# First version of a batched cross-attention layer with split float32r projections, stacked score matmuls, and a hand-synchronised five-engine pipeline

A Trainium2 kernel in raw Bass, reviewed for correctness before it was run.

## The reference

~~~python
import numpy as np
import jax
import jax.numpy as jnp
def _softmax(x, axis=-1):
    return jax.nn.softmax(x, axis=axis)
def _gelu(x):
    return jax.nn.gelu(x, approximate=True)
def _silu(x):
    return jax.nn.silu(x)
def _sigmoid(x):
    return jax.nn.sigmoid(x)
def _layernorm(x, axis=-1, eps=1e-05):
    m = jnp.mean(x, axis=axis, keepdims=True)
    v = jnp.var(x, axis=axis, keepdims=True)
    return (x - m) / jnp.sqrt(v + eps)
def _scatter_add(tgt, idx, src, axis=0):
    return tgt.at[idx].add(src)
def _segment_sum(src, seg, n):
    return jax.ops.segment_sum(src, seg, n)
kernel_name = 'mk_xattn_seq_d1_seqx_r4_0bd340'
def setup_inputs(seed: int=0):
    np.random.seed(seed)
    _w = jnp.asarray
    def _rec_inputs():
        import jax
        import jax.numpy as jnp
        _rk = jax.random.key(seed)
        x = -0.0002928 + 1 * jax.random.normal(jax.random.fold_in(_rk, 1), (8, 112, 256), jnp.float32)
        _lenS = 112 - jax.random.randint(jax.random.fold_in(_rk, 7), (8,), 0, max(1, 112 // 4) + 1, jnp.int32)
        _lenS2 = 375 - jax.random.randint(jax.random.fold_in(_rk, 8), (8,), 0, max(1, 375 // 4) + 1, jnp.int32)
        _ctx_1024P = jax.random.normal(jax.random.fold_in(_rk, 11), (8, 16, 256), jnp.float32)
        _ctx_1024c = jax.random.dirichlet(jax.random.fold_in(_rk, 511), 0.3 * jnp.ones((16,), jnp.float32), (8, 375))
        _ctx_1024t = jnp.einsum('bsk,bkd->bsd', _ctx_1024c, _ctx_1024P)
        _ctx_1024t = _ctx_1024t * jax.lax.rsqrt(jnp.mean(jnp.square(_ctx_1024t)) + 1e-12) * 0.953939
        ctx_1024 = -1.39393e-06 + 0.999914 * (_ctx_1024t + 0.3 * jax.random.normal(jax.random.fold_in(_rk, 611), (8, 375, 256), jnp.float32))
        return (x, ctx_1024)
    x, ctx_1024 = _rec_inputs()
    def _L0_xattn_setup():
        import jax, jax.numpy as jnp
        import numpy as np
        D_MODEL = 256
        N_HEADS = 16
        D_K = D_MODEL // N_HEADS
        LN_EPS = 1e-05
        def _attention(query, key_value, W_qkv, b_qkv, W_o, b_o, ln_gamma, ln_beta):
            B, Sq, _ = query.shape
            Skv = key_value.shape[1]
            Wq, Wk, Wv = (W_qkv[:D_MODEL], W_qkv[D_MODEL:2 * D_MODEL], W_qkv[2 * D_MODEL:])
            bq, bk, bv = (b_qkv[:D_MODEL], b_qkv[D_MODEL:2 * D_MODEL], b_qkv[2 * D_MODEL:])
            Q = (query @ Wq.T + bq).reshape(B, Sq, N_HEADS, D_K).transpose(0, 2, 1, 3)
            K = (key_value @ Wk.T + bk).reshape(B, Skv, N_HEADS, D_K).transpose(0, 2, 1, 3)
            V = (key_value @ Wv.T + bv).reshape(B, Skv, N_HEADS, D_K).transpose(0, 2, 1, 3)
            scores = jnp.einsum('bhqd,bhkd->bhqk', Q.astype(jnp.float32), K.astype(jnp.float32))
            scores = scores / np.sqrt(D_K)
            attn = jax.nn.softmax(scores, axis=-1)
            context = jnp.einsum('bhqk,bhkd->bhqd', attn, V.astype(jnp.float32)).astype(query.dtype)
            context = context.transpose(0, 2, 1, 3).reshape(B, Sq, D_MODEL)
            output = context @ W_o.T + b_o
            x = output + query
            mu = jnp.mean(x, axis=-1, keepdims=True)
            var = jnp.mean(jnp.square(x - mu), axis=-1, keepdims=True)
            return (x - mu) / jnp.sqrt(var + LN_EPS) * ln_gamma + ln_beta
        key = jax.random.key(seed)
        ks = jax.random.split(key, 8)
        B, Sq, Skv = (2, 512, 512)
        scale = 1.0 / np.sqrt(D_MODEL)
        return {'query': jax.random.normal(ks[0], (B, Sq, D_MODEL), dtype=jnp.float32), 'key_value': jax.random.normal(ks[1], (B, Skv, D_MODEL), dtype=jnp.float32), 'W_qkv': jax.random.normal(ks[2], (3 * D_MODEL, D_MODEL), dtype=jnp.float32) * scale, 'b_qkv': jax.random.normal(ks[3], (3 * D_MODEL,), dtype=jnp.float32) * 0.01, 'W_o': jax.random.normal(ks[4], (D_MODEL, D_MODEL), dtype=jnp.float32) * scale, 'b_o': jax.random.normal(ks[5], (D_MODEL,), dtype=jnp.float32) * 0.01, 'ln_gamma': jnp.ones((D_MODEL,), dtype=jnp.float32), 'ln_beta': jnp.zeros((D_MODEL,), dtype=jnp.float32)}
    _L0_xattn_all = _L0_xattn_setup()
    _L0_xattn_in = {k: v for k, v in _L0_xattn_all.items() if k in ('W_qkv', 'b_qkv', 'W_o', 'b_o', 'ln_gamma', 'ln_beta')}
    del _L0_xattn_all
    return {'x': x, 'ctx_1024': ctx_1024, 'L0_xattn_W_qkv': _L0_xattn_in['W_qkv'], 'L0_xattn_b_qkv': _L0_xattn_in['b_qkv'], 'L0_xattn_W_o': _L0_xattn_in['W_o'], 'L0_xattn_b_o': _L0_xattn_in['b_o'], 'L0_xattn_ln_gamma': _L0_xattn_in['ln_gamma'], 'L0_xattn_ln_beta': _L0_xattn_in['ln_beta']}
def reference(x, ctx_1024, L0_xattn_W_qkv, L0_xattn_b_qkv, L0_xattn_W_o, L0_xattn_b_o, L0_xattn_ln_gamma, L0_xattn_ln_beta):
    import jax
    import jax.numpy as jnp
    def _L0_xattn_ref(query, key_value, W_qkv, b_qkv, W_o, b_o, ln_gamma, ln_beta):
        import jax, jax.numpy as jnp
        import numpy as np
        D_MODEL = 256
        N_HEADS = 16
        D_K = D_MODEL // N_HEADS
        LN_EPS = 1e-05
        def _attention(query, key_value, W_qkv, b_qkv, W_o, b_o, ln_gamma, ln_beta):
            B, Sq, _ = query.shape
            Skv = key_value.shape[1]
            Wq, Wk, Wv = (W_qkv[:D_MODEL], W_qkv[D_MODEL:2 * D_MODEL], W_qkv[2 * D_MODEL:])
            bq, bk, bv = (b_qkv[:D_MODEL], b_qkv[D_MODEL:2 * D_MODEL], b_qkv[2 * D_MODEL:])
            Q = (query @ Wq.T + bq).reshape(B, Sq, N_HEADS, D_K).transpose(0, 2, 1, 3)
            K = (key_value @ Wk.T + bk).reshape(B, Skv, N_HEADS, D_K).transpose(0, 2, 1, 3)
            V = (key_value @ Wv.T + bv).reshape(B, Skv, N_HEADS, D_K).transpose(0, 2, 1, 3)
            scores = jnp.einsum('bhqd,bhkd->bhqk', Q.astype(jnp.float32), K.astype(jnp.float32))
            scores = scores / np.sqrt(D_K)
            attn = jax.nn.softmax(scores, axis=-1)
            context = jnp.einsum('bhqk,bhkd->bhqd', attn, V.astype(jnp.float32)).astype(query.dtype)
            context = context.transpose(0, 2, 1, 3).reshape(B, Sq, D_MODEL)
            output = context @ W_o.T + b_o
            x = output + query
            mu = jnp.mean(x, axis=-1, keepdims=True)
            var = jnp.mean(jnp.square(x - mu), axis=-1, keepdims=True)
            return (x - mu) / jnp.sqrt(var + LN_EPS) * ln_gamma + ln_beta
        return _attention(query, key_value, W_qkv, b_qkv, W_o, b_o, ln_gamma, ln_beta)
    x = _L0_xattn_ref(x, ctx_1024, L0_xattn_W_qkv, L0_xattn_b_qkv, L0_xattn_W_o, L0_xattn_b_o, L0_xattn_ln_gamma, L0_xattn_ln_beta)
    return x
_drawn_inputs = setup_inputs
def setup_inputs(seed=0):
    import zlib
    import numpy as np
    out = dict(_drawn_inputs(seed))
    spreads = {'L0_xattn_ln_gamma': (1.0, 0.2), 'L0_xattn_ln_beta': (0.0, 0.1)}
    factors = {'L0_xattn_b_qkv': 6.502, 'L0_xattn_b_o': 6.178}
    for name, (base, spread) in spreads.items():
        noise = np.random.default_rng([zlib.crc32(name.encode()), seed]).standard_normal(out[name].shape)
        drawn = base * np.exp(spread * noise) if base else spread * noise
        out[name] = jnp.asarray(drawn.astype(out[name].dtype))
    for name, factor in factors.items():
        out[name] = (out[name] * factor).astype(out[name].dtype)
    return out
~~~

## The kernel

A first version; none has passed the check yet.

The kernel computes 16-head cross-attention, output projection, residual and layer norm for eight batches in raw Bass. Operands are split into float32r high and low parts, and three cross products recover near-fp32 accuracy. Q and K are restacked through DRAM so that one 128-row matmul holds two heads, with two extra rows adding the negated row maximum. Batch i's exponentials and value matmuls overlap the maxima for batch i+1, the K projections for batch i+2, and the layer norm of batch i-1, all ordered by semaphores.

~~~python
from contextlib import ExitStack
import numpy as np
import concourse.bass as bass
from concourse import mybir
F32 = mybir.dt.float32
F32R = mybir.dt.float32r
ACT = mybir.ActivationFunctionType
ALU = mybir.AluOpType
AX_X = mybir.AxisListType.X
B, Q, KV, D, H, DK = 8, 112, 375, 256, 16, 16
EPS = 1e-5
PART = 128
EC = D // PART
NC = 3
KC = KV // NC
KVP = KV + 1
NP = H // 2
NG = H // 4
UNITS = NG * NC
GB = 4
QG = GB * Q
VW = DK + 1
SLOT = 16
KROW = NP * KVP
QROW = NP * QG
PRODUCTS = ((0, 0), (0, 1), (1, 0))
M0_JOBS = [("Q", 0, 0), ("K", 0, 0), ("V", 0, 0), ("K", 1, 0), ("Q", 1, 0), ("MT", 0)]
M1_JOBS = [("Q", 0, 1), ("K", 0, 1), ("V", 0, 1), ("K", 1, 1), ("Q", 1, 1), ("BIAS",)]
for _i in range(B + 1):
    if _i + 2 < B:
        M0_JOBS.append(("K", _i + 2, 0))
        M1_JOBS.append(("K", _i + 2, 1))
    if _i + 1 < B:
        M0_JOBS.append(("V", _i + 1, 0))
        M1_JOBS.append(("V", _i + 1, 1))
    if _i >= 1:
        M0_JOBS.append(("OT", _i - 1))
        M1_JOBS.append(("ONT", _i - 1))
        M1_JOBS.append(("OUT", _i - 1))
    if _i + 1 < B:
        M0_JOBS.append(("MT", _i + 1))
def build(nc, x_nat, xT, ctxT, wT, woT, b_cols, bv_cols, b_o, gamma, beta, out):
    q_dram = nc.dram_tensor("q_scratch", (2, 2, 2 * SLOT, QROW), F32, kind="Internal").ap()
    k_dram = nc.dram_tensor("k_scratch", (B, 2, 2 * SLOT, KROW), F32, kind="Internal").ap()
    ctx = ExitStack()
    with ctx:
        def sb(name, shape, dt=F32):
            return ctx.enter_context(nc.sbuf_tensor(name, shape, dt))
        def sem(name):
            return ctx.enter_context(nc.semaphore(name))
        pw = sb("pw", [PART, 4 * GB * Q])
        w_raw = pw[:, 0:EC * 3 * D].rearrange("p (e n) -> p e n", e=EC)
        p_tile = pw[:, :].rearrange("p (r j q) -> p r j q", r=4, j=4)
        w_hl = [sb(f"w_hl{s}", [PART, EC, 3 * D], F32R) for s in range(2)]
        wo = sb("wo", [PART, EC, D])
        x_raw = sb("x_raw", [PART, EC, B * Q])
        k_stack = [sb(f"k_stack{i}", [PART, NP, KVP], F32R) for i in range(2)]
        xk = sb("xk", [PART, 2 * EC * B * Q], F32R)
        x_hl = xk[:, :].rearrange("p (s e n) -> p s e n", s=2, e=EC)
        k_stack.append(xk[:, 0:KROW].rearrange("p (a n) -> p a n", a=NP))
        c_raw = [sb(f"c_raw{i}", [PART, EC, KVP]) for i in range(2)]
        c_hl = [sb(f"c_hl{i}", [PART, 2, EC, KVP], F32R) for i in range(3)]
        k_hl = [sb(f"k_hl{i}", [PART, 2, 2, KVP], F32R) for i in range(2)]
        q_hl = sb("q_hl", [PART, 2, 2, QG], F32R)
        q_stack = sb("q_stack", [PART, 2, NP, GB, 2 * PART], F32R)
        v_sb = [sb(f"v_sb{i}", [PART, NC, H, VW]) for i in range(2)]
        ident = sb("ident", [PART, PART])
        xb = sb("xb", [Q, B, D])
        bqk = sb("bqk", [PART, 4])
        bv = sb("bv", [PART, EC])
        bv_rows = sb("bv_rows", [PART, EC, Q])
        bo_rows = sb("bo_rows", [Q, D])
        g_rows = sb("g_rows", [Q, D])
        be_rows = sb("be_rows", [Q, D])
        mx = [sb(f"mx{i}", [Q, 2, NP]) for i in range(2)]
        neg_m_hi = [sb(f"neg_m_hi{i}", [Q, 2, NP], F32R) for i in range(2)]
        neg_m = [sb(f"neg_m{i}", [Q, 2, 2, NP]) for i in range(2)]
        shift = [sb(f"shift{i}", [2 * 2 * NP, Q], F32R) for i in range(2)]
        o_raw = [sb(f"o_raw{i}", [PART, NG * Q]) for i in range(2)]
        rden = sb("rden", [Q, H, 1])
        o_norm = [sb(f"o_norm{i}", [Q, H, DK]) for i in range(2)]
        o_normT = [sb(f"o_normT{i}", [PART, EC, Q]) for i in range(2)]
        z = [sb(f"z{i}", [Q, D]) for i in range(2)]
        stats = sb("stats", [Q, 6])
        mv = [sb(f"mv{i}", [Q, 2]) for i in range(2)]
        var_eps = sb("var_eps", [Q, 1])
        minus_half = sb("minus_half", [Q, 1])
        rstd = sb("rstd", [Q, 1])
        y = [sb(f"y{i}", [Q, D]) for i in range(2)]
        yo = [sb(f"yo{i}", [Q, D]) for i in range(2)]
        def bank(name):
            return ctx.enter_context(nc.psum_tensor(name, [PART, 512], F32))
        st_bank = [bank(f"st_bank{i}") for i in range(2)]
        mx_bank = [bank(f"mx_bank{i}") for i in range(2)]
        pv_bank = [bank(f"pv_bank{i}") for i in range(2)]
        m_bank = [bank(f"m_bank{i}") for i in range(2)]
        w_in, x_in, bqk_in, const_in = sem("w_in"), sem("x_in"), sem("bqk_in"), sem("const_in")
        c_in = [sem(f"c_in{i}") for i in range(2)]
        q_written, k_written = sem("q_written"), sem("k_written")
        q_in = [sem(f"q_in{g}") for g in range(2)]
        k_in = [sem(f"k_in{i}") for i in range(3)]
        shift_in = [sem(f"shift_in{i}") for i in range(2)]
        stored = [sem(f"stored{i}") for i in range(2)]
        w_hi, w_lo, x_hi, x_lo = sem("w_hi"), sem("w_lo"), sem("x_hi"), sem("x_lo")
        c_hi, c_lo, c_pad = sem("c_hi"), sem("c_lo"), sem("c_pad")
        ident_clear, ident_ready = sem("ident_clear"), sem("ident_ready")
        ones_ready, pv_clear = sem("ones_ready"), sem("pv_clear")
        q_clear = [sem(f"q_clear{g}") for g in range(2)]
        v_ones, bv_ready = sem("v_ones"), sem("bv_ready")
        m_full = [sem(f"m_full{i}") for i in range(2)]
        q_hi, q_lo, k_hi, k_lo = sem("q_hi"), sem("q_lo"), sem("k_hi"), sem("k_lo")
        v_ready = sem("v_ready")
        max_full, max_read = sem("max_full"), sem("max_read")
        neg_hi, neg_ready, shift_ready = sem("neg_hi"), sem("neg_ready"), sem("shift_ready")
        st_full, exp_done, pv_done = sem("st_full"), sem("exp_done"), sem("pv_done")
        o_raw_ready, rden_ready = sem("o_raw_ready"), sem("rden_ready")
        o_norm_ready, o_normT_ready = sem("o_norm_ready"), sem("o_normT_ready")
        bias_ready, xb_ready = sem("bias_ready"), sem("xb_ready")
        z_ready, stats_ready, mv_ready = sem("z_ready"), sem("stats_ready"), sem("mv_ready")
        half_ready, var_ready = sem("half_ready"), sem("var_ready")
        rstd_ready, y_ready, y_scaled, yo_ready = sem("rstd_ready"), sem("y_ready"), sem("y_scaled"), sem("yo_ready")
        CONSTS = 6
        def m_job(*job):
            m = 0 if job in M0_JOBS else 1
            return m, (M0_JOBS, M1_JOBS)[m].index(job)
        last_read = {
            "Q": lambda g, t: (q_lo, 2 * g + t + 1),
            "K": lambda b, t: (k_lo, 2 * b + t + 1),
            "V": lambda b, n: (v_ready, 2 * b + n + 1),
            "BIAS": lambda: (bias_ready, 1),
            "MT": lambda b: (shift_ready, b + 1),
            "OT": lambda b: (o_norm_ready, b + 1),
            "ONT": lambda b: (o_normT_ready, b + 1),
            "OUT": lambda b: (z_ready, b + 1),
        }
        def wait_full(eng, *job):
            m, n = m_job(*job)
            eng.wait_ge(m_full[m], n + 1)
            return m_bank[m]
        block = ctx.enter_context(nc.Block())
        @block.sync
        def _(sp):
            wsrc = wT.rearrange("(e p) n -> p e n", p=PART)
            sp.dma_start(x_raw[:, :, :], xT.rearrange("(e p) n -> p e n", p=PART)).then_inc(x_in, 16)
            sp.dma_start(w_raw, wsrc).then_inc(w_in, 16)
            csrc = ctxT.rearrange("(e p) b n -> p e b n", p=PART)
            def load_context(b):
                if b >= 2:
                    sp.wait_ge(c_lo, b - 1)
                sp.dma_start(c_raw[b % 2][:, :, 0:KV], csrc[:, :, b, :]).then_inc(c_in[b % 2], 16)
            sp.dma_start(bqk[:, :], b_cols).then_inc(bqk_in, 16)
            load_context(0)
            load_context(1)
            sp.dma_start(bv[:, :], bv_cols).then_inc(const_in, 16)
            sp.dma_start(wo[:, :, :], woT.rearrange("(e p) n -> p e n", p=PART)).then_inc(const_in, 16)
            sp.dma_start(xb[:, :, :], x_nat.rearrange("b q d -> q b d")).then_inc(const_in, 16)
            sp.dma_start(bo_rows[:, :], b_o.partition_broadcast(Q)).then_inc(const_in, 16)
            sp.dma_start(g_rows[:, :], gamma.partition_broadcast(Q)).then_inc(const_in, 16)
            sp.dma_start(be_rows[:, :], beta.partition_broadcast(Q)).then_inc(const_in, 16)
            def stack_q(g):
                sp.wait_ge(q_hi, 2 * g + 2)
                sp.wait_ge(q_lo, 2 * g + 2)
                sp.dma_start(q_dram[g].rearrange("s (r4) (p n) -> (r4 p) s n", p=4),
                             q_hl[:, :, :, :].rearrange("r s t n -> r s (t n)").bitcast(F32)).then_inc(q_written, 16)
                sp.wait_ge(q_written, 16 * (g + 1))
                sp.wait_ge(q_clear[g], 2 - g)
                for side in range(2):
                    for slot, part in enumerate((0, 0, 1)):
                        row = 64 * side + SLOT * slot
                        sp.dma_start(
                            q_stack[row:row + SLOT, g, :, :, side * PART:side * PART + Q]
                            .rearrange("d a b q -> d (a b) q").bitcast(F32),
                            q_dram[g, part, side * SLOT:(side + 1) * SLOT, :]
                            .rearrange("d (ab q) -> d ab q", q=Q)).then_inc(q_in[g], 16)
            def stack_k(b):
                sp.wait_ge(k_hi, 2 * b + 2)
                sp.wait_ge(k_lo, 2 * b + 2)
                sp.dma_start(k_dram[b].rearrange("s (r4) (p n) -> (r4 p) s n", p=4),
                             k_hl[b % 2][:, :, :, :].rearrange("r s t n -> r s (t n)").bitcast(F32)).then_inc(k_written, 16)
                sp.wait_ge(k_written, 16 * (b + 1))
                if b >= 3:
                    sp.wait_ge(st_full, UNITS * (b - 2))
                sp.wait_ge(ones_ready, min(b, 2) + 1)
                for side in range(2):
                    row = 64 * side
                    flat = k_stack[b % 3][row:row + 3 * SLOT, :, :].rearrange("r a n -> r (a n)").bitcast(F32)
                    src = k_dram[b, :, side * SLOT:(side + 1) * SLOT, :]
                    sp.dma_start(flat[0:2 * SLOT, :], src).then_inc(k_in[b % 3], 16)
                    sp.dma_start(flat[2 * SLOT:3 * SLOT, :], src[0]).then_inc(k_in[b % 3], 16)
            def stack_shift(b):
                sp.wait_ge(shift_ready, b + 1)
                for side in range(2):
                    row = 64 * side + 3 * SLOT
                    sp.dma_start(q_stack[row:row + 2, b // GB, :, b % GB, side * PART:side * PART + Q]
                                 .bitcast(F32),
                                 shift[b % 2][2 * NP * side:2 * NP * (side + 1), :].bitcast(F32)).then_inc(shift_in[b % 2], 16)
            def store(b):
                sp.wait_ge(yo_ready, b + 1)
                sp.dma_start(out[b], yo[b % 2][:, :]).then_inc(stored[b % 2], 16)
            load_context(2)
            stack_q(0)
            stack_k(0)
            stack_k(1)
            stack_q(1)
            stack_shift(0)
            for i in range(B):
                if i + 3 < B:
                    load_context(i + 3)
                if i + 2 < B:
                    stack_k(i + 2)
                if i + 1 < B:
                    stack_shift(i + 1)
                if i >= 1:
                    store(i - 1)
            store(B - 1)
            for i in range(2):
                sp.wait_ge(stored[i], 16 * (B // 2))
        @block.gpsimd
        def _(pool):
            nc.gpsimd.memset(q_stack[:, 0, 0:NP // 2, :, :].bitcast(F32), 0.0).then_inc(q_clear[0], 1)
            nc.gpsimd.memset(k_stack[0][:, :, :].bitcast(F32), 1.0).then_inc(ones_ready, 1)
            nc.gpsimd.memset(ident[:, :], 0.0).then_inc(ident_clear, 1)
            pool.wait_ge(ident_clear, 1)
            nc.gpsimd.affine_select(out=ident[:, :], in_=ident[:, :], compare_op=ALU.not_equal, fill=1.0,
                                    base=0, pattern=[[-1, PART]], channel_multiplier=1).then_inc(ident_ready, 1)
            def context_lo(b):
                pool.wait_ge(c_hi, b + 1)
                nc.gpsimd.tensor_tensor(c_hl[b % 3][:, 1, :, :], c_raw[b % 2][:, :, :],
                                        c_hl[b % 3][:, 0, :, :].bitcast(F32), op=ALU.subtract).then_inc(c_lo, 1)
            context_lo(0)
            nc.gpsimd.memset(k_stack[1][:, :, :].bitcast(F32), 1.0).then_inc(ones_ready, 1)
            context_lo(1)
            nc.gpsimd.memset(q_stack[:, 1, :, :, :].bitcast(F32), 0.0).then_inc(q_clear[1], 1)
            context_lo(2)
            for t in range(2):
                wait_full(pool, "Q", 1, t)
            nc.gpsimd.memset(k_stack[2].bitcast(F32), 1.0).then_inc(ones_ready, 1)
            pool.wait_ge(bias_ready, 1)
            for b in range(B):
                nc.gpsimd.tensor_tensor(xb[:, b, :], xb[:, b, :], bo_rows[:, :], op=ALU.add).then_inc(xb_ready, 1)
            nc.gpsimd.memset(minus_half[:, :], -0.5).then_inc(half_ready, 1)
            pool.wait_ge(half_ready, 1)
            def inverse_deviation(b):
                pool.wait_ge(mv_ready, b + 1)
                if b >= 1:
                    pool.wait_ge(y_ready, b)
                nc.gpsimd.tensor_scalar(var_eps[:, :], mv[b % 2][:, 1:2], EPS, None,
                                        op0=ALU.add).then_inc(var_ready, 1)
                pool.wait_ge(var_ready, b + 1)
                nc.gpsimd.tensor_tensor(rstd[:, :], var_eps[:, :], minus_half[:, :],
                                        op=ALU.pow).then_inc(rstd_ready, 1)
            def scale_rows(b):
                pool.wait_ge(y_ready, b + 1)
                if b >= 2:
                    pool.wait_ge(stored[b % 2], 16 * (b // 2))
                nc.gpsimd.tensor_tensor(yo[b % 2][:, :], y[b % 2][:, :], g_rows[:, :],
                                        op=ALU.mult).then_inc(y_scaled, 1)
                pool.wait_ge(y_scaled, b + 1)
                nc.gpsimd.tensor_tensor(yo[b % 2][:, :], yo[b % 2][:, :], be_rows[:, :],
                                        op=ALU.add).then_inc(yo_ready, 1)
            for i in range(B + 1):
                if i + 3 < B:
                    context_lo(i + 3)
                if i >= 1:
                    inverse_deviation(i - 1)
                    scale_rows(i - 1)
        @block.scalar
        def _(act):
            act.wait_ge(x_in, 16)
            nc.scalar.copy(x_hl[:, 0, :, :], x_raw[:, :, :]).then_inc(x_hi, 1)
            act.wait_ge(w_in, 16)
            nc.scalar.copy(w_hl[0][:, :, :], w_raw).then_inc(w_hi, 1)
            act.wait_ge(bqk_in, 16)
            def q_hi_part(g, t):
                src = wait_full(act, "Q", g, t)
                if g == 1:
                    act.wait_ge(q_written, 16)
                nc.scalar.activation(q_hl[:, 0, t, :], src[:, 0:QG], ACT.Identity,
                                     bias=bqk[:, t:t + 1]).then_inc(q_hi, 1)
            def k_hi_part(b, t):
                src = wait_full(act, "K", b, t)
                if b >= 2:
                    act.wait_ge(k_written, 16 * (b - 1))
                nc.scalar.activation(k_hl[b % 2][:, 0, t, :], src[:, 0:KVP], ACT.Identity,
                                     bias=bqk[:, 2 + t:3 + t]).then_inc(k_hi, 1)
            def v_part(b, n):
                src = wait_full(act, "V", b, n)
                if b >= 2:
                    act.wait_ge(pv_done, UNITS * (b - 1))
                else:
                    act.wait_ge(v_ones, b + 1)
                c0, chunks = (0, 2) if n == 0 else (2, 1)
                nc.scalar.copy(v_sb[b % 2][0:KC, c0:c0 + chunks, :, 0:DK],
                               src[0:KC, 0:chunks * D].rearrange("p (c h d) -> p c h d", c=chunks, h=H)
                               ).then_inc(v_ready, 1)
            q_hi_part(0, 0)
            q_hi_part(0, 1)
            k_hi_part(0, 0)
            k_hi_part(0, 1)
            v_part(0, 0)
            v_part(0, 1)
            k_hi_part(1, 0)
            k_hi_part(1, 1)
            q_hi_part(1, 0)
            q_hi_part(1, 1)
            act.wait_ge(w_lo, 1)
            def take_o(b):
                act.wait_ge(pv_done, UNITS * (b + 1))
                if b >= 2:
                    m, n = m_job("OT", b - 2)
                    act.wait_ge(m_full[m], n + 1)
                nc.scalar.copy(o_raw[b % 2][:, :], pv_bank[b % 2][:, 0:NG * Q]).then_inc(o_raw_ready, 1)
            def take_o_norm_t(b):
                src = wait_full(act, "ONT", b)
                nc.scalar.copy(o_normT[b % 2][:, :, :],
                               src[:, 0:EC * Q].rearrange("p (k q) -> p k q", k=EC)).then_inc(o_normT_ready, 1)
            for i in range(B):
                for u in range(UNITS):
                    n = UNITS * i + u
                    act.wait_ge(st_full, n + 1)
                    if n >= 4:
                        act.wait_ge(pv_done, n - 3)
                    nc.scalar.activation(
                        p_tile[0:KC, n % 4, :, :],
                        st_bank[n % 2][0:KC, :].rearrange("p (j q) -> p j q", j=4)[:, :, 0:Q],
                        ACT.Exp, scale=float(DK) ** -0.5).then_inc(exp_done, 1)
                    if u < 2 and i + 2 < B:
                        k_hi_part(i + 2, u)
                    if u == 1 and i >= 1:
                        take_o(i - 1)
                    if u in (2, 4) and i + 1 < B:
                        v_part(i + 1, u // 2 - 1)
                    if u == 5 and i >= 1:
                        take_o_norm_t(i - 1)
            take_o(B - 1)
            take_o_norm_t(B - 1)
        @block.vector
        def _(dve):
            nc.vector.memset(q_stack[:, 0, NP // 2:NP, :, :].bitcast(F32), 0.0).then_inc(q_clear[0], 1)
            for i in range(2):
                nc.vector.memset(c_raw[i][:, :, KV:KVP], 0.0).then_inc(c_pad, 1)
                nc.vector.memset(pv_bank[i][:, :], 0.0).then_inc(pv_clear, 1)
                nc.vector.memset(v_sb[i][:, :, :, DK:VW], 1.0).then_inc(v_ones, 1)
            def context_hi(b):
                dve.wait_ge(c_in[b % 2], 16 * (b // 2 + 1))
                if b >= 3:
                    m, n = m_job("V", b - 3, 1)
                    dve.wait_ge(m_full[m], n + 1)
                if b < 2:
                    dve.wait_ge(c_pad, b + 1)
                nc.vector.tensor_copy(c_hl[b % 3][:, 0, :, :], c_raw[b % 2][:, :, :]).then_inc(c_hi, 1)
            dve.wait_ge(x_hi, 1)
            nc.vector.tensor_tensor(x_hl[:, 1, :, :], x_raw[:, :, :], x_hl[:, 0, :, :].bitcast(F32),
                                    op=ALU.subtract).then_inc(x_lo, 1)
            context_hi(0)
            dve.wait_ge(w_hi, 1)
            nc.vector.tensor_tensor(w_hl[1][:, :, :], w_raw, w_hl[0][:, :, :].bitcast(F32),
                                    op=ALU.subtract).then_inc(w_lo, 1)
            context_hi(1)
            dve.wait_ge(bqk_in, 16)
            def q_lo_part(g, t):
                m, _ = m_job("Q", g, t)
                dve.wait_ge(q_hi, 2 * g + t + 1)
                nc.vector.scalar_tensor_tensor(
                    out=q_hl[:, 1, t, :], in0=m_bank[m][:, 0:QG], scalar=bqk[:, t:t + 1],
                    in1=q_hl[:, 0, t, :].bitcast(F32), op0=ALU.add, op1=ALU.subtract).then_inc(q_lo, 1)
            def k_lo_part(b, t):
                m, _ = m_job("K", b, t)
                dve.wait_ge(k_hi, 2 * b + t + 1)
                nc.vector.scalar_tensor_tensor(
                    out=k_hl[b % 2][:, 1, t, :], in0=m_bank[m][:, 0:KVP], scalar=bqk[:, 2 + t:3 + t],
                    in1=k_hl[b % 2][:, 0, t, :].bitcast(F32), op0=ALU.add, op1=ALU.subtract).then_inc(k_lo, 1)
            q_lo_part(0, 0)
            q_lo_part(0, 1)
            k_lo_part(0, 0)
            k_lo_part(0, 1)
            k_lo_part(1, 0)
            k_lo_part(1, 1)
            q_lo_part(1, 0)
            q_lo_part(1, 1)
            context_hi(2)
            dve.wait_ge(const_in, 16 * CONSTS)
            for e in range(EC):
                last = nc.vector.tensor_copy(bv_rows[:, e, :], bv[:, e:e + 1].to_broadcast([PART, Q]))
            last.then_inc(bv_ready, 1)
            src = wait_full(dve, "BIAS")
            nc.vector.tensor_tensor(bo_rows[:, :], src[0:Q, 0:D], bo_rows[:, :], op=ALU.add).then_inc(bias_ready, 1)
            def head_max(b, h):
                n = H * b + h
                dve.wait_ge(max_full, n + 1)
                nc.vector.tensor_reduce(mx[b % 2][:, h % 2, h // 2:h // 2 + 1], mx_bank[n % 2][0:Q, 0:KV],
                                        axis=AX_X, op=ALU.max).then_inc(max_read, 1)
            def negate(b):
                dve.wait_ge(max_read, H * (b + 1))
                nc.vector.tensor_scalar(neg_m_hi[b % 2][:, :, :], mx[b % 2][:, :, :], -1.0, None,
                                        op0=ALU.mult).then_inc(neg_hi, 1)
                dve.wait_ge(neg_hi, 2 * b + 1)
                nc.vector.tensor_copy(neg_m[b % 2][:, :, 0, :],
                                      neg_m_hi[b % 2][:, :, :].bitcast(F32)).then_inc(neg_hi, 1)
                nc.vector.scalar_tensor_tensor(
                    out=neg_m[b % 2][:, :, 1, :], in0=mx[b % 2][:, :, :], scalar=-1.0,
                    in1=neg_m_hi[b % 2][:, :, :].bitcast(F32), op0=ALU.mult, op1=ALU.subtract
                ).then_inc(neg_ready, 1)
            def take_shift(b):
                src = wait_full(dve, "MT", b)
                if b >= 2:
                    dve.wait_ge(shift_in[b % 2], 32 * (b // 2))
                nc.vector.tensor_copy(shift[b % 2][:, :], src[0:2 * 2 * NP, 0:Q]).then_inc(shift_ready, 1)
            def normalise(b):
                src = wait_full(dve, "OT", b)[0:Q, :].rearrange("p (h c) -> p h c", h=H)
                nc.vector.reciprocal(rden[:, :, :], src[:, :, DK:VW]).then_inc(rden_ready, 1)
                dve.wait_ge(rden_ready, b + 1)
                nc.vector.tensor_tensor(o_norm[b % 2][:, :, :], src[:, :, 0:DK],
                                        rden[:, :, :].to_broadcast([Q, H, DK]), op=ALU.mult
                                        ).then_inc(o_norm_ready, 1)
            def layer_norm(b):
                src = wait_full(dve, "OUT", b)
                dve.wait_ge(xb_ready, b + 1)
                nc.vector.tensor_tensor(z[b % 2][:, :], src[0:Q, D:2 * D], xb[:, b, :], op=ALU.add).then_inc(z_ready, 1)
                dve.wait_ge(z_ready, b + 1)
                nc.vector.bn_stats(stats[:, :], z[b % 2][:, :]).then_inc(stats_ready, 1)
                dve.wait_ge(stats_ready, b + 1)
                nc.vector.bn_aggr(mv[b % 2][:, :], stats[:, :]).then_inc(mv_ready, 1)
            def scale_to_norm(b):
                dve.wait_ge(rstd_ready, b + 1)
                if b >= 2:
                    dve.wait_ge(y_scaled, b - 1)
                nc.vector.tensor_scalar(y[b % 2][:, :], z[b % 2][:, :], mv[b % 2][:, 0:1], rstd[:, 0:1], op0=ALU.subtract,
                                        op1=ALU.mult).then_inc(y_ready, 1)
            for h in range(H):
                head_max(0, h)
            negate(0)
            take_shift(0)
            for i in range(B):
                for u in range(UNITS):
                    if u < H // 2 and i + 1 < B:
                        head_max(i + 1, 2 * u)
                        head_max(i + 1, 2 * u + 1)
                    if u < 2 and i + 2 < B:
                        k_lo_part(i + 2, u)
                    if u == 3 and i >= 1:
                        normalise(i - 1)
                    if u == 6 and i >= 1:
                        layer_norm(i - 1)
                    if u == 7 and i >= 1:
                        scale_to_norm(i - 1)
                    if u == 8 and i + 1 < B:
                        negate(i + 1)
                    if u == 9 and i + 1 < B:
                        take_shift(i + 1)
                    if u == 10 and i + 3 < B:
                        context_hi(i + 3)
            normalise(B - 1)
            layer_norm(B - 1)
            scale_to_norm(B - 1)
        @block.tensor
        def _(pe):
            def claim(*job):
                m, n = m_job(*job)
                if n >= 1:
                    kind, *at = (M0_JOBS, M1_JOBS)[m][n - 1]
                    done, count = last_read[kind](*at)
                    pe.wait_ge(done, count)
                return m_bank[m], m_full[m]
            def project(dst, lhs, rhs):
                terms = [(a, c, e) for a, c in PRODUCTS for e in range(EC)]
                for k, (a, c, e) in enumerate(terms):
                    last = nc.tensor.matmul(dst, lhs(a, e), rhs(c, e), start=(k == 0), stop=(k == len(terms) - 1))
                return last
            def q_project(g, t):
                dst, full = claim("Q", g, t)
                project(dst[:, 0:QG], lambda a, e: w_hl[a][:, e, t * PART:(t + 1) * PART],
                        lambda a, e: x_hl[:, a, e, g * QG:(g + 1) * QG]).then_inc(full, 1)
            def k_project(b, t):
                dst, full = claim("K", b, t)
                pe.wait_ge(c_lo, b + 1)
                project(dst[:, 0:KVP], lambda a, e: w_hl[a][:, e, D + t * PART:D + (t + 1) * PART],
                        lambda a, e: c_hl[b % 3][:, a, e, :]).then_inc(full, 1)
            def v_project(b, n):
                dst, full = claim("V", b, n)
                for c in ((0, 1), (2,))[n]:
                    last = project(dst[0:KC, (c % 2) * D:(c % 2 + 1) * D],
                                   lambda a, e: c_hl[b % 3][:, a, e, c * KC:(c + 1) * KC],
                                   lambda a, e: w_hl[a][:, e, 2 * D:3 * D])
                last.then_inc(full, 1)
            def scores_for_max(b, h):
                n = H * b + h
                if n >= 2:
                    pe.wait_ge(max_read, n - 1)
                side = h % 2
                nc.tensor.matmul(mx_bank[n % 2][0:Q, 0:KVP],
                                 q_stack[:, b // GB, h // 2, b % GB, side * PART:side * PART + Q],
                                 k_stack[b % 3][:, h // 2, :], start=True, stop=True).then_inc(max_full, 1)
            def transpose_max(b):
                dst, full = claim("MT", b)
                pe.wait_ge(neg_ready, b + 1)
                nc.tensor.transpose(dst[0:2 * 2 * NP, 0:Q], neg_m[b % 2][:, :, :, :].rearrange("q s l a -> q (s l a)"),
                                    ident[0:Q, 0:Q]).then_inc(full, 1)
            def shifted_scores(i, u):
                n, g, c = UNITS * i + u, u // NC, u % NC
                if u == 0:
                    pe.wait_ge(shift_in[i % 2], 32 * (i // 2 + 1))
                if n >= 2:
                    pe.wait_ge(exp_done, n - 1)
                for k in range(2):
                    last = nc.tensor.matmul(st_bank[n % 2][0:KC, k * 2 * PART:(k + 1) * 2 * PART],
                                            k_stack[i % 3][:, 2 * g + k, c * KC:(c + 1) * KC],
                                            q_stack[:, i // GB, 2 * g + k, i % GB, :], start=True, stop=True)
                last.then_inc(st_full, 1)
            def values(n):
                b, u = n // UNITS, n % UNITS
                g, c = u // NC, u % NC
                pe.wait_ge(exp_done, n + 1)
                if u == 0:
                    pe.wait_ge(v_ready, 2 * b + 2)
                    if b >= 2:
                        pe.wait_ge(o_raw_ready, b - 1)
                for j in range(4):
                    last = nc.tensor.matmul(pv_bank[b % 2][32 * j:32 * j + VW, g * Q:(g + 1) * Q],
                                            v_sb[b % 2][0:KC, c, 4 * g + j, :], p_tile[0:KC, n % 4, j, :],
                                            start=(c == 0), stop=(c == NC - 1))
                last.then_inc(pv_done, 1)
            def transpose_o(b):
                dst, full = claim("OT", b)
                pe.wait_ge(o_raw_ready, b + 1)
                for g in range(NG):
                    last = nc.tensor.transpose(dst[0:Q, g * PART:(g + 1) * PART],
                                               o_raw[b % 2][:, g * Q:(g + 1) * Q], ident[:, :])
                last.then_inc(full, 1)
            def transpose_o_norm(b):
                dst, full = claim("ONT", b)
                pe.wait_ge(o_norm_ready, b + 1)
                flat = o_norm[b % 2][:, :, :].rearrange("q h d -> q (h d)")
                for k in range(EC):
                    last = nc.tensor.transpose(dst[:, k * Q:(k + 1) * Q], flat[:, k * PART:(k + 1) * PART],
                                               ident[0:Q, 0:Q])
                last.then_inc(full, 1)
            def out_project(b):
                dst, full = claim("OUT", b)
                pe.wait_ge(o_normT_ready, b + 1)
                for k in range(EC):
                    last = nc.tensor.matmul(dst[0:Q, D:2 * D], o_normT[b % 2][:, k, :], wo[:, k, :],
                                            start=(k == 0), stop=(k == EC - 1))
                last.then_inc(full, 1)
            pe.wait_ge(x_lo, 1)
            pe.wait_ge(w_lo, 1)
            q_project(0, 0)
            q_project(0, 1)
            k_project(0, 0)
            k_project(0, 1)
            v_project(0, 0)
            v_project(0, 1)
            k_project(1, 0)
            k_project(1, 1)
            q_project(1, 0)
            q_project(1, 1)
            pe.wait_ge(bv_ready, 1)
            dst, full = claim("BIAS")
            for e in range(EC):
                last = nc.tensor.matmul(dst[0:Q, 0:D], bv_rows[:, e, :], wo[:, e, :], start=(e == 0), stop=(e == EC - 1))
            last.then_inc(full, 1)
            pe.wait_ge(q_in[0], 16 * 6)
            pe.wait_ge(k_in[0], 16 * 4)
            for h in range(H):
                scores_for_max(0, h)
            pe.wait_ge(ident_ready, 1)
            pe.wait_ge(pv_clear, 2)
            transpose_max(0)
            for i in range(B):
                for u in range(UNITS):
                    shifted_scores(i, u)
                    if i + u:
                        values(UNITS * i + u - 1)
                    if u < H // 2 and i + 1 < B:
                        if u == 0:
                            pe.wait_ge(k_in[(i + 1) % 3], 64 * ((i + 1) // 3 + 1))
                            if i + 1 == GB:
                                pe.wait_ge(q_in[1], 16 * 6)
                        scores_for_max(i + 1, 2 * u)
                        scores_for_max(i + 1, 2 * u + 1)
                    if u < 2 and i + 2 < B:
                        k_project(i + 2, u)
                    if u in (2, 4) and i + 1 < B:
                        v_project(i + 1, u // 2 - 1)
                    if u == 3 and i >= 1:
                        transpose_o(i - 1)
                    if u == 5 and i >= 1:
                        transpose_o_norm(i - 1)
                    if u == 6 and i >= 1:
                        out_project(i - 1)
                    if u == 9 and i + 1 < B:
                        transpose_max(i + 1)
            values(UNITS * B - 1)
            transpose_o(B - 1)
            transpose_o_norm(B - 1)
            out_project(B - 1)
def by_stack(a):
    rest = a.shape[1:]
    return a.reshape(4, 2, 2, DK, *rest).transpose(1, 2, 3, 0, *range(4, 4 + len(rest))).reshape(D, *rest)
def kernel(x, ctx_1024, L0_xattn_W_qkv, L0_xattn_b_qkv, L0_xattn_W_o, L0_xattn_b_o, L0_xattn_ln_gamma,
           L0_xattn_ln_beta):
    import concourse.bacc as bacc
    from concourse.bass_utils import run_bass_kernel_spmd
    x, ctx_1024, w, b, w_o = (np.asarray(a) for a in (x, ctx_1024, L0_xattn_W_qkv, L0_xattn_b_qkv, L0_xattn_W_o))
    w_rows = np.concatenate([by_stack(w[0:D]), by_stack(w[D:2 * D]), w[2 * D:]])
    b_qk = np.concatenate([by_stack(b[0:D]), by_stack(b[D:2 * D])])
    arrays = {
        "x_nat": x,
        "xT": x.reshape(B * Q, D).T,
        "ctxT": ctx_1024.transpose(2, 0, 1),
        "wT": w_rows.T,
        "woT": w_o.T,
        "b_cols": b_qk.reshape(4, PART).T,
        "bv_cols": b[2 * D:].reshape(EC, PART).T,
        "b_o": np.asarray(L0_xattn_b_o),
        "gamma": np.asarray(L0_xattn_ln_gamma),
        "beta": np.asarray(L0_xattn_ln_beta),
    }
    arrays = {name: np.ascontiguousarray(a) for name, a in arrays.items()}
    nc = bacc.Bacc("TRN2", target_bir_lowering=False, num_devices=1)
    args = [nc.dram_tensor(name, a.shape, mybir.dt.from_np(a.dtype), kind="ExternalInput").ap()
            for name, a in arrays.items()]
    out = nc.dram_tensor("out", (B, Q, D), F32, kind="ExternalOutput").ap()
    build(nc, *args, out)
    return run_bass_kernel_spmd(nc, [arrays], core_ids=[0]).results[0]["out"]
~~~

## The check

The check is the build for the chip, then a run in the instruction-level simulator with its race detector on. The run must end, and the outputs must be finite and agree with the reference within bounds. The ways it can end:

A. it passes
B. a data race: two accesses to the same memory (SBUF, PSUM or DRAM) that nothing orders, a PSUM bank conflict among them
C. a semaphore race: a wait that different increments can meet, or an increment or clear that is not ordered with a wait and can change what the wait sees
D. deadlock or hang: instructions wait on each other for ever, whether the build finds the cycle, the simulator stops, or the run times out
E. NaN or inf turns up in an output or on the way
F. wrong values: finite, but they differ from the reference by more than the check allows
G. a read of memory that was never written or still holds another tile's data, or an access out of bounds
H. the build refuses the kernel: no space, an operand or instruction that the hardware rules do not allow, or a check of the builder such as low-precision accumulation
I. the chip stops the program with an error

## The review, before the run

**Cross-engine order in the steady loop (least trusted).** GpSimd has two jobs per trip: the low half of a future context, then the layer-norm tail of the previous batch.
- Its loop runs `context_lo(i + 3)` first, then `inverse_deviation(i - 1)` and `scale_rows(i - 1)`.
- VectorE does `scale_to_norm(i - 1)` at `u == 7` and `context_hi(i + 3)` at `u == 10`.

At trip i=0, GpSimd runs `context_lo(3)`, which needs `c_hi` ≥ 4. VectorE supplies it at i=0, u=10. This closes.

At trip i=1, GpSimd enters `context_lo(4)` and blocks on `pool.wait_ge(c_hi, b + 1)`, which is `c_hi` ≥ 5.
- `c_hi` is 4 at that point: contexts 0, 1 and 2 from the prologue and context 3 from trip 0.
- The fifth increment comes only from `context_hi(4)`, at VectorE i=1, u=10.
- VectorE first reaches u=7 and blocks on `dve.wait_ge(rstd_ready, b + 1)`, which is `rstd_ready` ≥ 1.
- The only producer of `rstd_ready` is `inverse_deviation(0)`, which stands behind the blocked `context_lo(4)` in GpSimd's in-order stream.

GpSimd therefore waits for VectorE's u=10, while VectorE at u=7 waits for GpSimd. No other engine increments either semaphore.

The rest then drains. VectorE never runs `negate(2)` at u=8, so TensorE stops in `transpose_max(2)` at u=9 on `neg_ready` ≥ 3. ScalarE runs out of `st_full`. SP stops in `stack_shift(2)` on `shift_ready` ≥ 3. `stored` never reaches its final counts.

**The path up to that point closes.**
- The prologue has no cycle. `load_context(2)` needs `c_lo` ≥ 1, which comes from `context_hi(0)` and `context_lo(0)` alone. Q group 1 needs `q_written` ≥ 16, which `stack_q(0)` supplies.
- `layer_norm(0)` can finish: `xb_ready` is raised before the GpSimd loop, and `OUT(0)` is issued by TensorE at i=1, u=6.

**Buffers and banks.**
- `m_bank`: TensorE's issue order matches `M0_JOBS` (K, V, OT, MT) and `M1_JOBS` (K, V, ONT, OUT). `claim` waits for the last reader, and `k_lo` and `q_lo` follow the ScalarE read of the same bank. Safe.
- `st_bank` (`exp_done` ≥ n-1), `mx_bank` (`max_read` ≥ n-1) and `p_tile` (`pv_done` ≥ n-3): each wait covers the previous user of the slot. Safe.
- `pv_bank`: four heads use four quadrants, and each group's three chunks finish before the next `start`. By the Trainium skill's PSUM page, a start clears written-bits rather than data, so finished groups and the memset rows survive. Safe.
- `k_stack[2]` over `x_hl`: the memset waits for both Q group 1 jobs. `pw` over `w_raw`: ScalarE waits for `w_lo`. Safe.
- `k_stack[0]` reused by batch 3 waits for `st_full` ≥ 12, after all readers of batch 0. `c_hl`, `k_hl`, `v_sb` and `shift` have equivalent waits. Safe.

**Semaphore totals.** `q_in` 6×16=96, `k_in` 4×16=64 per use, `shift_in` 2×16=32, and `const_in` 6×16=96. `q_clear[0]` is 2 from two engines and is waited only at its total. Safe.

**Layout.** `by_stack` gives row `side*64 + d*4 + i` for pair `2i+t`. The DRAM rearrange turns this into row `side*16+d` and column `(pair, n)`. The slots pair q_hi·k_hi, q_hi·k_lo and q_lo·k_hi. The two shift rows meet ones, and the remaining rows meet zeros. Correct.

**Space and uninitialised reads.** SBUF adds up to about 210,200 bytes per partition, under the roughly 208 KiB (212,992 bytes) on the skill's SBUF page. PSUM uses all eight banks exactly. The context pad column is memset before `context_hi`, and `o_raw`'s unused rows come from cleared PSUM.

**Numerics.** The subtracted maximum cancels in softmax. The folded value bias is valid because each row of weights sums to one.

**Build risk.** Some DMAs pair different shapes with equal element counts, such as `[2,8,112]` from `[16,112]`. float32r tiles are also filled through F32 bitcasts. No line shown settles whether the builder accepts these.

Chances: A 2%, B 2%, C 1%, D 87%, E 1%, F 1%, G 1%, H 4%, I 1%.
Forecast: D

## The result

The version deadlocked.

~~~text
DeadlockException: Deadlock detected!
simulate(): machine quiescent with 52 timeline(s) still parked — deadlock:
  core 0 I-135: parked on SemWait { wait: SyncWait { sync_type: semaphore, id: 143, ant_name: Some("shift_ready"), wait_mode: sem_ge_imm, wait_value: Some(3), wait_reg: None }, receive_overhead_ns: 0 }
  core 0 I-1729: parked on DeviceAcquire { device: Engine { engine: PE, component: WAIT_STAGE }, role: OTHER, parts: DeviceParts { mask: 65535, mode: 0 } }
  core 0 I-1729: parked on SemWait { wait: SyncWait { sync_type: semaphore, id: 142, ant_name: Some("neg_ready"), wait_mode: sem_ge_imm, wait_value: Some(3), wait_reg: None }, receive_overhead_ns: 29 }
  core 0 I-1731: parked on DeviceAcquire { device: Engine { engine: PE, component: WAIT_STAGE }, role: OTHER, parts: DeviceParts { mask: 65535, mode: 0 } }
  core 0 I-1732: parked on DeviceAcquire { device: Engine { engine: PE, component: WAIT_STAGE }, role: OTHER, parts: DeviceParts { mask: 65535, mode: 0 } }
  core 0 I-1734: parked on DeviceAcquire { device: Engine { engine: PE, component: WAIT_STAGE }, role: OTHER, parts: DeviceParts { mask: 65535, mode: 0 } }
  core 0 I-1735: parked on DeviceAcquire { device: Engine { engine: PE, component: WAIT_STAGE }, role: OTHER, parts: DeviceParts { mask: 65535, mode: 0 } }
  core 0 I-1736: parked on DeviceAcquire { device: Engine { engine: PE, component: WAIT_STAGE }, role: OTHER, parts: DeviceParts { mask: 65535, mode: 0 } }
  core 0 I-1737: parked on DeviceAcquire { device: Engine { engine: PE, component: WAIT_STAGE }, role: OTHER, parts: DeviceParts { mask: 65535, mode: 0 } }
  core 0 I-1739: parked on DeviceAcquire { device: Engine { engine: PE, component: WAIT_STAGE }, role: OTHER, parts: DeviceParts { mask: 65535, mode: 0 } }
  core 0 I-1744: parked on DeviceAcquire { device: Engine { engine: PE, component: ISSUE_QUEUE }, role: OTHER, parts: DeviceParts { mask: 65535, mode: 0 } }
  core 0 I-1744: parked on DeviceAcquire { device: Engine { engine: PE, component: SEQ }, role: OTHER, parts: DeviceParts { mask: 65535, mode: 0 } }
  core 0 I-250: parked on SemWait { wait: SyncWait { sync_type: semaphore, id: 121, ant_name: Some("c_hi"), wait_mode: sem_ge_imm, wait_value: Some(5), wait_reg: None }, receive_overhead_ns: 35 }
  core 0 I-252: parked on DeviceAcquire { device: Engine { engine: Pool, component: WAIT_STAGE }, role: OTHER
~~~

## The repair

A later version passed the same check. Against the failing version:

~~~diff
--- before.py
+++ after.py
@@ -259,11 +259,11 @@
                 nc.gpsimd.tensor_tensor(yo[b % 2][:, :], yo[b % 2][:, :], be_rows[:, :],
                                         op=ALU.add).then_inc(yo_ready, 1)
             for i in range(B + 1):
-                if i + 3 < B:
-                    context_lo(i + 3)
                 if i >= 1:
                     inverse_deviation(i - 1)
                     scale_rows(i - 1)
+                if i + 3 < B:
+                    context_lo(i + 3)
         @block.scalar
         def _(act):
             act.wait_ge(x_in, 16)
~~~

## Which parts matter

Each of these was run through the same check:

- only the part of the repair at lines 262 to 263 (from `if i + 3 < B:`) of the failing version: deadlocked, as before
- only the part of the repair at lines 267 to 267 (from `@block.scalar`) of the failing version: failed with a data race ("RaceCondition: Single-core race (core 0) / WRITE(c_hl0) without proper synchronization with prior op WRITE(c_hl0) which is Pool instruction #25, but this WRITE is only synchronized with Pool instructions through #24. / Prior Instruction I-248 :  PL TensorTensor wait:S[c_hi]>=4 out=[dt.float32r@c_hl0_set+752:[[1504, 128], [1, 752]]] in=[dt.float32@c_raw1_set:[[752, 128], [1, 752]], dt.float32@c_hl0_set:[[1504, 128], [1, 752]]] op=AluOpType.subtract  update:S[c_lo]++1")

## Why

The fault is the order of two calls in GpSimd's loop, set against the order of two calls in VectorE's loop.

**Code order on GpSimd, trip 1.** The loop first runs `context_lo(i + 3)`, which is `context_lo(4)`. It then runs `inverse_deviation(i - 1)` and `scale_rows(i - 1)` for batch 0. The waiter `pool.wait_ge(c_hi, b + 1)`, with value 5, stands in front of the only producer of the first `rstd_ready` increment.

**Code order on VectorE, trip 1.** At `u == 7` it runs `scale_to_norm(0)`, which begins with `dve.wait_ge(rstd_ready, b + 1)`, value 1. Only at `u == 10` does it run `context_hi(4)`, which makes the fifth increment of `c_hi`. Three increments come from the prologue and the fourth from trip 0.

So GpSimd is held at `c_hi` ≥ 5 by work that VectorE has behind its own wait. VectorE is held at `rstd_ready` ≥ 1 by work that GpSimd has behind its own wait. Nothing else increments either semaphore. Trip 0 does not show the fault, because the `i >= 1` guards skip the layer-norm tail on both engines.

**The message.** I-250 is parked on `c_hi` with `wait_value: Some(5)`, and only `context_lo(4)` waits for that value. The other two semaphore waits printed are consequences. VectorE never reaches `negate(2)` at `u == 8`, so I-1729 is parked on `neg_ready` ≥ 3, the wait of `transpose_max(2)`. `take_shift(2)` is never reached either, so I-135 is parked on `shift_ready` ≥ 3, the wait of `stack_shift(2)`. The remaining PE and Pool entries are waits for a device, one of them by I-1729 itself and the others by instructions queued behind these.

**The repair.** The deletion and the insertion are one move: the `context_lo(i + 3)` call goes from the head of the GpSimd trip to its end. In trip 1 GpSimd now serves `inverse_deviation(0)` and `scale_rows(0)` first. That releases VectorE's `u == 7`, VectorE goes on to `u == 10`, and `c_hi` reaches 5. GpSimd's order now matches VectorE's in every trip where both jobs exist, i = 1 to 4. The move does not starve TensorE: `k_project(4)` waits for `c_lo` ≥ 5 at i = 2, and `context_lo(4)` ends GpSimd's trip 1. This removes the cycle itself, and the later version passed the check.

**The parts.** Neither half works alone, and the runs decide this.
- With only the early call deleted, the kernel deadlocked. By the code, `context_lo(3)` to `context_lo(7)` then never run, `c_lo` stops at 3, and `k_project(3)` waits for 4. The message of that run is not printed, so the exact wait is read from the code.
- With only the late call added, `context_lo(3)` runs twice in trip 0. Both calls wait for `c_hi` ≥ 4 and write the low half of `c_hl[0]`, with no semaphore ordering them. The race report names exactly this: two writes of `c_hl0`, the prior one carrying `wait:S[c_hi]>=4`. The early `context_lo(4)` is still in place there, so the cycle would remain, but the race stopped the run first.

No other line changed.

**What is not settled.** The printed list is cut off before any VectorE entry, so the `rstd_ready` wait comes from the code and not from the tool. Moving VectorE's `context_hi(i + 3)` ahead of `u == 7` might also break the cycle; not run.

## On a chip

A chip would be expected to hang too: the cycle lies in the kernel's own waits, and the Trainium skill's page "Debugging Trainium Hangs" lists an unsatisfiable set of semaphore waits as a cause of hangs, while its tensor-engine page describes the VectorE and GpSimd queues as strict FIFO. The hang would appear as an execution timeout. Nothing shown was run on a chip.

## The review in hindsight

The review was right in letter and in cause. The deciding step was to write out trip 1 of both loops in code order and count `c_hi`. Its words "GpSimd enters `context_lo(4)` and blocks on `pool.wait_ge(c_hi, b + 1)`, which is `c_hi` ≥ 5" match I-250, and it then found the only `rstd_ready` producer behind that wait. It also checked trip 0 separately and saw that it closes, so it did not stop at the first trip.

Its predicted aftermath matches two printed entries: TensorE in `transpose_max(2)` on `neg_ready` ≥ 3, and SP in `stack_shift(2)` on `shift_ready` ≥ 3. Its statements about ScalarE and about VectorE's wait are not contradicted, but the printed excerpt does not reach them.

It left the "Build risk" about DMA shapes and F32 bitcasts open at 4%. The failing version reached the simulator and the repaired one passed, so that doubt is closed. No flaw in the review affects the result.

## What to carry to other kernels

When two in-order engines each run several jobs per trip and feed each other, write both job lists side by side and check that the shared jobs come in the same order. An early prefetch call can block the very work its producer needs next. Check the first trip in which all the guarded jobs exist, since here trip 0 closed and trip 1 did not. A move is a deletion and an insertion together: here the deletion alone deadlocked and the insertion alone raced by writing the same buffer twice.
